# A change to a kernel

A Trainium2 kernel in raw Bass. Each change is traced through the code before it is run; then its result is given, and at the end why.

## The inputs

From the reference program:

~~~python
kernel_name = 'mk_early_fusion_embed_d2_tok_img1024_r4_a4c287'
~~~

The reference program's inputs, by name, type and shape:

~~~text
x: float32 [32, 3, 96, 96]
x_txt: int32 [32, 77]
L0_tok_W: float32 [768, 256]
L0_tok_b: float32 [256]
L0_tok_cls_token: float32 [1, 1, 256]
L0_txt_emb: float32 [8000, 256]
L0_txt_pos_emb: float32 [512, 256]
L0_txt_ln1_g: float32 [256]
L0_txt_ln1_b: float32 [256]
L0_txt_ln2_g: float32 [256]
L0_txt_ln2_b: float32 [256]
L0_txt_ln3_g: float32 [256]
L0_txt_ln3_b: float32 [256]
L0_txt_Wq: float32 [256, 1024]
L0_txt_bq: float32 [1024]
L0_txt_Wk: float32 [256, 1024]
L0_txt_bk: float32 [1024]
L0_txt_Wv: float32 [256, 1024]
L0_txt_bv: float32 [1024]
L0_txt_Wo: float32 [1024, 256]
L0_txt_bo: float32 [256]
L0_txt_W1: float32 [256, 1024]
L0_txt_b1: float32 [1024]
L0_txt_W2: float32 [1024, 256]
L0_txt_b2: float32 [256]
L0_attn_W_qkv: float32 [2048, 256]
L0_attn_conv_w: float32 [2048, 1, 4]
L0_attn_W_z: float32 [1024, 256]
L0_attn_W_b: float32 [16, 256]
L0_attn_W_a: float32 [16, 256]
L0_attn_dt_bias: float32 [16]
L0_attn_A_log: float32 [16]
L0_attn_norm_weight: float32 [64]
L0_attn_W_out: float32 [256, 1024]
L0_ffn_gate_w: float32 [32, 256]
L0_ffn_w_gate_up: float32 [32, 256, 256]
L0_ffn_w_down: float32 [32, 128, 256]
L0_ffn_shared_w_gate_up: float32 [256, 256]
L0_ffn_shared_w_down: float32 [128, 256]
L1_attn_W_in: float32 [256, 1024]
L1_attn_conv_w: float32 [512, 1, 4]
L1_attn_conv_b: float32 [512]
L1_attn_W_xproj: float32 [512, 33]
L1_attn_A_log: float32 [512, 16]
L1_attn_D: float32 [512]
L1_attn_W_out: float32 [512, 256]
L1_ffn_proj: float32 [256, 16]
L1_ffn_C1: float32 [16, 128]
L1_ffn_Win1: float32 [257, 128]
L1_ffn_Wout1: float32 [1024, 128]
L1_ffn_C2: float32 [16, 128]
L1_ffn_Win2: float32 [1025, 128]
L1_ffn_Wout2: float32 [256, 128]
~~~

## The kernel

This version passes the check below. Parts that the changes do not touch are left out, as marked.

~~~python
from contextlib import ExitStack
import concourse.bass as bass
from concourse import mybir
F32 = mybir.dt.float32
I32 = mybir.dt.int32
U32 = mybir.dt.uint32
ALU = mybir.AluOpType
ACT = mybir.ActivationFunctionType
AX_X = mybir.AxisListType.X
B = 32
D = 256
KD = D // 128
NI = 36
NT = 77
S = 1 + NI + NT
# ... lines 16 to 18 left out
H = 16
DH = 64
# ... lines 21 to 28 left out
class Chain:
    def __init__(self, eng, sem):
        self.eng, self.sem, self.n = eng, sem, 0
    def __call__(self, ins):
        self.n += 1
        ins.then_inc(self.sem, 1)
        self.eng.wait_ge(self.sem, self.n)
    def note(self, ins):
        self.n += 1
        ins.then_inc(self.sem, 1)
    def sync(self):
        self.eng.wait_ge(self.sem, self.n)
    def end(self):
        if self.n:
            self.eng.wait_ge(self.sem, self.n)
            self.eng.sem_clear(self.sem)
# ... lines 45 to 47 left out
class Core:
    def __init__(self, nc, ctx, dram):
        self.nc, self.ctx, self.dram = nc, ctx, dram
        self.sem_ctx, self.sems = ctx, []
    def sem(self, name):
        self.sems.append(self.sem_ctx.enter_context(self.nc.semaphore(name)))
        return self.sems[-1]
    def gpsimd_dma_sem(self, name):
        return self.ctx.enter_context(self.nc.semaphore(name))
# ... lines 57 to 68 left out
    def keep(self, name, shape, dt=F32):
        return self.ctx.enter_context(self.nc.sbuf_tensor(name, shape, dt))
def constants(c, rows_x, hid):
# ... lines 72 to 76 left out
    c.after = c.keep("after", [S, S])
    c.before = c.keep("before", [S, S])
# ... lines 79 to 81 left out
    filled, selected, cls_in = c.sem("filled"), c.sem("selected"), c.sem("cls_in")
# ... lines 83 to 112 left out
def image_tokens(c, hid):
# ... lines 114 to 116 left out
    with ExitStack() as ctx:
# ... lines 118 to 122 left out
        patch_in, imgw_in, img_mm, img_ready = (c.sem(n) for n in ("patch_in", "imgw_in", "img_mm", "img_ready"))
        img_out = [c.sem(f"img_out{n}") for n in range(2)]
# ... lines 125 to 158 left out
def text_attention(c, x1d, aT):
# ... lines 160 to 166 left out
    with ExitStack() as ctx:
        def sb(name, shape, dt=F32):
            return ctx.enter_context(nc.sbuf_tensor(name, shape, dt))
# ... lines 170 to 173 left out
        rows = sb("rows", [NT, B], U32)
# ... lines 175 to 181 left out
        ps = ctx.enter_context(nc.psum_tensor("t_ps", [128, 8, 512], F32))
        (tw_in, tok_in, rows_ready, x0_ready, var_ready, rstd_ready, x1_ready, x1_t, xT_ready, qk_mm, qk_ready, s_mm,
         sm_ready, sub_done, exp_done, p_ready, pt_mm, pt_ready, v_mm, v_ready, pv_mm, at_ready, mask_ready, even_mm, t_dve) = (
            c.sem("t_" + n) for n in (
# ... lines 186 to 188 left out
        x1_out = [c.sem(f"t_x1_out{k}") for k in range(2)]
        emb_in = [c.gpsimd_dma_sem(f"emb_in{k}") for k in range(2)]
        TW = 9
        with nc.Block() as block:
# ... lines 193 to 217 left out
            def _(pool):
                def gather(i):
                    if i >= 2:
                        pool.wait_ge(x0_ready, i - 1)
                    pool.indirect_dma_start(out=emb[i % 2][:, :], out_offset=None, in_=dr["L0_txt_emb"],
                                            in_offset=bass.IndirectOffsetOnAxis(ap=rows[:, i:i + 1], axis=0)).then_inc(emb_in[i % 2], 16)
# ... lines 224 to 232 left out
            def _(dve):
# ... lines 234 to 277 left out
                dve.tensor_copy(rows[:, :], tmpf[:, :]).then_inc(rows_ready, 1)
# ... lines 279 to 307 left out
            def _(act):
# ... lines 309 to 314 left out
                def v_read(i):
                    for n in range(2):
# ... lines 317 to 319 left out
                        act.copy(v[i % 2][:, n * 512:(n + 1) * 512], ps[0:NT, 7 - n, :]).then_inc(v_ready, 1)
# ... lines 321 to 323 left out
                def pT_read(i):
                    for b, (lo, hi) in enumerate(HB):
# ... lines 326 to 328 left out
                        act.copy(pT[:, lo:hi, :], ps[0:NT, 3 + b % 2, 0:(hi - lo) * NT].rearrange("p (h t) -> p h t", t=NT)).then_inc(pt_ready, 1)
# ... lines 330 to 456 left out
def text_mlp(c, x1d, aT, hid):
# ... lines 458 to 463 left out
    with ExitStack() as ctx:
        def sb(name, shape, dt=F32):
            return ctx.enter_context(nc.sbuf_tensor(name, shape, dt))
# ... lines 467 to 476 left out
        ps = ctx.enter_context(nc.psum_tensor("m_ps", [128, 8, 512], F32))
        (mw_in, wo_mm, ao_ready, var2_ready, rstd2_ready, var3_ready, rstd3_ready, x3_ready, x3_t, xT_ready, h_mm, gelu_done,
         o_mm, o_ready, x2_ready, m_dve) = (
            c.sem("m_" + n) for n in ("w_in", "wo_mm", "ao_ready", "var2_ready", "rstd2_ready", "var3_ready", "rstd3_ready",
                                      "x3_ready", "x3_t", "xT_ready", "h_mm", "gelu_done", "o_mm", "o_ready", "x2_ready", "dve"))
        x1_in = [c.sem(f"m_x1_in{k}") for k in range(2)]
        out = [c.sem(f"m_out{k}") for k in range(2)]
# ... lines 484 to 498 left out
        with nc.Block() as block:
# ... lines 500 to 591 left out
            def _(act):
                def xT_read(m):
# ... lines 594 to 596 left out
                    for k in range(KD):
                        act.activation(xT[:, k, :], ps[:, 2, k * U:(k + 1) * U], ACT.Identity, bias=o3[:, k:k + 1],
                                       scale=g3[:, k:k + 1]).then_inc(xT_ready, 1)
# ... lines 600 to 659 left out
def prepare(c, hid, xts, gates):
# ... lines 661 to 663 left out
    with ExitStack() as ctx:
        def sb(name, shape, dt=F32):
            return ctx.enter_context(nc.sbuf_tensor(name, shape, dt))
        w_ab, bias, coef = sb("w_ab", [128, KD, 2 * H]), sb("ab_bias", [S, H]), sb("ab_coef", [S, 2 * H])
        hs = [sb(f"g_h{n}", [S, GS, D]) for n in range(2)]
# ... lines 669 to 672 left out
        ps = ctx.enter_context(nc.psum_tensor("g_ps", [128, 6, 512], F32))
        (gw_in, gvar_ready, grstd_ready, gxn_ready, g_t, gxT_ready, ab_mm, ab_read, abs_done, log1p_done, g_dve, g_act) = (
            c.sem(n) for n in ("gw_in", "gvar_ready", "grstd_ready", "gxn_ready", "g_t", "gxT_ready", "ab_mm",
                               "ab_read", "abs_done", "log1p_done", "g_dve", "g_act"))
        h_in = [c.sem(f"g_h_in{n}") for n in range(2)]
        xT_out = [c.sem(f"g_xT_out{n}") for n in range(2)]
        with nc.Block() as block:
            @block.sync
            def _(sp):
                def load(g):
                    sp.dma_start(hs[g % 2][:, :, :], hid[g * GS:(g + 1) * GS].rearrange("b s d -> s b d")).then_inc(h_in[g % 2], 16)
# ... lines 684 to 706 left out
            def _(dve):
# ... lines 708 to 717 left out
                def scale(g):
# ... lines 719 to 754 left out
            def _(act):
                ch = Chain(act, g_act)
                for g in range(GROUPS):
# ... lines 758 to 761 left out
                    act.copy(xT[g % 2][:, :, :], ps[:, 2 * (g % 2):2 * (g % 2) + 2, 0:L]).then_inc(gxT_ready, 1)
# ... lines 763 to 795 left out
class Pair:
    def __init__(self, j, off):
        self.j, self.off = j, off
        self.n = j * 2 + off
        self.par = off % 2
    def shift(self, d):
        return Pair(self.j, self.off + d)
    def sample(self, s):
        return self.n * 2 + s
# ... lines 805 to 810 stand in the diff
    BW, NB = 32, 4
    W = 2 * S
    PAIRS = B // 2
    blocks = [(q, slice(q * BW, min((q + 1) * BW, S)), min(BW, S - q * BW)) for q in range(NB)]
    CHAINS = [(0, 0), (0, 1), (1, 0), (1, 1)]
    VBANK, XBANK = (4, 5, 0, 1), (6, 7, 2, 3)
    nd = nc.dram_tensor("blocks_n", (2, H, NB, BW, BW), F32, kind="Internal").ap()
    ud = nc.dram_tensor("blocks_u", (2, H, NB, BW, BW), F32, kind="Internal").ap()
    vd = nc.dram_tensor("blocks_v", (2, H, NB, BW, BW), F32, kind="Internal").ap()
    HALVES = (slice(0, 2 * BW), slice(2 * BW, S))
    JOINS = [(slice(0, BW), slice(BW, 2 * BW), 0), (slice(2 * BW, 3 * BW), slice(3 * BW, S), BW)]
    with ExitStack() as ctx:
        def sb(name, shape, dt=F32):
            return ctx.enter_context(nc.sbuf_tensor(name, shape, dt))
# ... lines 825 to 827 left out
        taps, gain, qmask = sb("taps", [128, CT, TAPS]), sb("gain", [128, 1]), sb("qmask", [S, S])
        xT, xz = sb("d_xT", [128, KD, W]), sb("d_xz", [128, KD, W])
        raw = sb("raw", [128, CT, 2, TAPS - 1 + S])
        yqk, yv = sb("y_qk", [128, 8, 2, S]), [sb(f"y_v{n}", [128, 8, 2, S]) for n in range(2)]
# ... lines 832 to 835 left out
        ue, tmp = sb("ue", [128, BW, BW]), sb("elim_tmp", [128, 256])
        ut = [sb(f"ut{s}", [S, H, S]) for s in range(2)]
        x, zs = [sb(f"upd{s}", [S, H, DH]) for s in range(2)], [sb(f"join{s}", [S, H, BW]) for s in range(2)]
        sz, on_t = [sb(f"sz{s}", [S, H * DH]) for s in range(2)], [sb(f"on{s}", [128, H * DH]) for s in range(2)]
        on, uet = [t[0:S, :] for t in on_t], on_t[0]
        ms, h = [sb(f"ms{s}", [S, H]) for s in range(2)], [sb(f"d_h{s}", [S, D]) for s in range(2)]
        oT = sb("oT", [128, 8, S])
        ps = ctx.enter_context(nc.psum_tensor("d_ps", [128, 8, 512], F32))
# ... lines 844 to 857 stand in the diff
        INIT = 5
        def hs(g):
            return slice(8 * g, 8 * g + 8)
        def first_turns(iteration):
            iteration(Pair(0, -1), a=False, z=False, d=False)
            iteration(Pair(0, 0), z=False, d=False)
            iteration(Pair(0, 1), d=False)
            iteration(Pair(0, 2))
            iteration(Pair(0, 3))
# ... lines 867 to 872 left out
        with nc.Block() as block:
            @block.sync
            def _(sp):
                def load_x(r):
                    need(sp, qkv_mm, r.n * 8)
                    sp.sem_inc(sp_gate, 1)
                    sp.dma_start(xT[:, :, :], xts[:, :, bass.ds(r.n * W, W)]).then_inc(xT_in, 16)
                def store_h(r, s):
                    sp.wait_ge(h_r, r.n * 2 + s + 1)
                    sp.sem_inc(sp_gate, 1)
                    sp.dma_start(hid[bass.ds(r.sample(s), 1)].rearrange("b s d -> (b s) d"), h[s][:, :]).then_inc(h_out[s], 16)
                def blocks_out(p, s):
                    sp.wait_ge(nt_r, p.n * 8 + 4 * s + 4)
                    sp.sem_inc(sp_gate, 1)
                    if s == 0:
                        need(sp, ue_in, p.n * 16)
                    for q, rows, w in blocks:
                        sp.dma_start(nd[s, :, q, 0:w, 0:w].rearrange("h j i -> j h i"), nt[p.par][s][rows, :, rows]).then_inc(nd_out, 16)
                def iteration(p, a=True, proj=True, z=True, d=True):
                    if d:
                        r = p.shift(-2)
                        for s in range(2):
                            need(sp, h_out[s], r.n * 16)
                            sp.sem_inc(sp_gate, 1)
                            sp.dma_start(h[s][:, :], hid[bass.ds(r.sample(s), 1)].rearrange("b s d -> (b s) d")).then_inc(h_in[s], 16)
                    if a:
                        blocks_out(p, 0)
                    if d:
                        store_h(p.shift(-2), 0)
                    if z:
                        r = p.shift(-1)
                        sp.wait_ge(elim_r, r.n + 1)
# ... lines 905 to 910 stand in the diff
                        sp.sem_inc(sp_gate, 1)
# ... lines 912 to 922 stand in the diff
                    if proj and (not isinstance(p.n, int) or p.n + 2 < PAIRS):
                        load_x(p.shift(2))
                    if a:
                        need(sp, z_mm, p.n * 4)
                        sp.sem_inc(sp_gate, 1)
                        sp.dma_start(xz[:, :, :], xts[:, :, bass.ds(p.n * W, W)]).then_inc(xz_in, 16)
                    if d:
                        store_h(p.shift(-2), 1)
# ... lines 931 to 956 left out
            def _(pool):
                def query_decay(p, t):
                    v, o = divmod(t, 2)
                    s, u = divmod(v, 2)
                    if t == 0:
                        need(pool, o_mm, p.n * 4 - 4)
                    pool.wait_ge(e_r, p.n * 8 + t + 1)
                    pool.wait_ge(qm_r, p.n * 4 + v + 1)
                    pool.tensor_tensor(
                        qd[p.par][s][:, hs(u), :].rearrange("p (a o b) t -> p a o b t", o=2, b=2)[:, :, o],
                        e[o][:, :, :].rearrange("p (a b) t -> p a b t", b=2),
                        qm[u][:, o, :, :].unsqueeze(2).to_broadcast([S, 2, 2, S]), ALU.mult).then_inc(qd_r, 1)
                def clear_x(r, s):
# ... lines 970 to 975 stand in the diff
                def mask_blocks(p):
                    pool.wait_ge(ue_in, p.n * 16 + 16)
                    pool.sem_inc(pool_gate, 1)
                    pool.affine_select(out=ue[:, :, :], in_=ue[:, :, :], compare_op=ALU.is_ge, fill=0.0, base=0,
                                       pattern=[[-1, BW], [1, BW]], channel_multiplier=0).then_inc(sel_r, 1)
                    pool.wait_ge(sel_r, p.n * 2 + 1)
                    pool.sem_inc(pool_gate, 1)
                    pool.affine_select(out=ue[:, :, :], in_=ue[:, :, :], compare_op=ALU.not_equal, fill=-1.0, base=0,
                                       pattern=[[-1, BW], [1, BW]], channel_multiplier=0).then_inc(sel_r, 1)
                def iteration(p, a=True, proj=True, z=True, d=True):
                    r = p.shift(-2)
                    for v in range(4):
                        if a:
                            query_decay(p, 2 * v)
                            query_decay(p, 2 * v + 1)
                        if d and v == 0:
                            gate_power(r, 0)
                            gate_power(r, 1)
# ... lines 994 to 999 stand in the diff
                for s in range(2):
                    pool.memset(ut[s][:, :, :], 0.0).then_inc(d_init, 1)
                    pool.memset(zs[s][:, :, :], 0.0).then_inc(d_init, 1)
                first_turns(iteration)
                with pool.Fori(0, LOOPS) as j:
                    for k in range(2):
                        iteration(Pair(j, 4 + k))
                last_turns(iteration)
            @block.vector
            def _(dve):
                ch = Chain(dve, d_dve)
                def eliminate(r, first, last):
                    if first == 1:
                        dve.wait_ge(sel_r, r.n * 2 + 2)
                    for j in range(first, last):
                        part = tmp[:, 0:j * (BW - 1 - j)].rearrange("p (c i) -> p c i", c=j)
                        ch(dve.tensor_tensor(part, ue[:, j, j + 1:].unsqueeze(1).to_broadcast([128, j, BW - 1 - j]),
                                             ue[:, 0:j, j:j + 1].to_broadcast([128, j, BW - 1 - j]), ALU.mult))
                        step = dve.tensor_tensor(ue[:, 0:j, j + 1:], ue[:, 0:j, j + 1:], part, ALU.subtract)
                        if j == BW - 2:
                            step.then_inc(elim_r, 1)
                        else:
                            ch(step)
                def turn_inverse(r):
                    dve.wait_ge(elim_r, r.n + 1)
# ... lines 1025 to 1040 stand in the diff
                    dve.wait_ge(kq_mm, p.n * 8 + 2 * v + 2)
                    need(dve, qd_r, p.n * 8 + 2 * v - 2)
                    dve.tensor_tensor(qm[u][:, :, :, :], kq[:, :, :, 0, :],
                                      qmask[:, :].unsqueeze(1).unsqueeze(1).to_broadcast([S, 2, 2, S]), ALU.mult).then_inc(qm_r, 1)
                    if v == 0:
                        need(dve, p_mm, p.n * 4 - 4)
                        need(dve, nd_out, p.n * 128 - 128)
# ... lines 1048 to 1057 left out
                def gate_scale(r, s):
                    dve.wait_ge(rms_r, r.n * 2 + s + 1)
# ... lines 1060 to 1062 left out
                    dve.wait_ge(wo_mm, r.n * 2 + s + 1)
                    dve.wait_ge(h_in[s], r.n * 16 + 16)
                    dve.tensor_tensor(h[s][:, :], h[s][:, :], ps[0:S, 6, 0:D], ALU.add).then_inc(h_r, 1)
                def gate_silu(r, n):
                    s, cols = n // 2, slice((n % 2) * 512, (n % 2 + 1) * 512)
# ... lines 1068 to 1074 stand in the diff
                            y = yqk[:, t, :, :] if t < 8 else yv[r.par][:, t - 8, :, :]
                            if k > 1:
                                dve.wait_ge(conv_r, r.n * 48 + 12 * n + 4 * (k - 2) + i + 1)
                            dve.scalar_tensor_tensor(y, raw[:, t, :, k:k + S], taps[:, t, k:k + 1], y, ALU.mult, ALU.add).then_inc(conv_r, 1)
                def silu(r, half):
                    y = yv[r.par] if half else yqk
                    y = y[:, :, :, :].rearrange("p c s t -> p (c s) t")
                    th = raw[:, 8 * half:8 * half + 8, :, TAPS - 1:].rearrange("p c s t -> p (c s) t")
# ... lines 1083 to 1089 left out
                def iteration(p, a=True, proj=True, z=True, d=True):
                    r, done, nxt = p.shift(-1), p.shift(-2), p.shift(1)
# ... lines 1092 to 1113 left out
                    if z:
                        eliminate(r, 20, BW - 1)
# ... lines 1116 to 1118 left out
                    if z:
                        gate_silu(r, 0)
                        gate_silu(r, 1)
                    if a:
                        unit(p, 3)
# ... lines 1124 to 1131 stand in the diff
                        conv(nxt, 2)
                        silu(nxt, 0)
                        conv(nxt, 3)
                    if z:
                        gated(r, 0)
                    if proj:
                        silu(nxt, 1)
# ... lines 1139 to 1154 left out
            def _(act):
# ... lines 1156 to 1166 left out
                def decay_terms(p, v):
                    s, u = divmod(v, 2)
                    for o in range(2):
                        need(act, dec_mm, p.n * 8 + 2 * v + o - 1)
                        for m in range(4):
                            head = 8 * u + 4 * (m // 2) + 2 * o + m % 2
                            last = act.activation(gl[o][:, m, :], c.upto[:, :], ACT.Copy,
                                                  scale=gates[:, bass.ds(p.sample(s), 1), head:head + 1].rearrange("p a h -> p (a h)"))
                        last.then_inc(gl_r, 1)
                def gate_squares(r, s):
                    act.wait_ge(og_r, r.n * 4 + 2 * s + 2)
                    if s == 0:
                        act.wait_ge(vd_out, r.n * 16 + 16)
                    need(act, ot_mm, r.n * 4 + 2 * s - 2)
                    act.activation(on[s][:, :], sz[s][:, :], ACT.Square).then_inc(osq_r, 1)
                def raw_read(r, f):
                    if f == 0:
                        need(act, yy_r, r.n * 2)
                    act.wait_ge(qkv_mm, r.n * 8 + f + 1)
                    act.copy(raw[:, 2 * f:2 * f + 2, :, TAPS - 1:],
                             ps[:, f % 2, 0:2 * W].rearrange("p (c s t) -> p c s t", c=2, s=2)).then_inc(raw_r, 1)
                def first_tap(r, n):
# ... lines 1189 to 1199 stand in the diff
                    act.wait_ge(conv_r, r.n * 48 + 24 * half + 24)
                    act.activation(raw[:, 8 * half:8 * half + 8, :, TAPS - 1:].rearrange("p c s t -> p (c s) t"),
                                   y[:, :, :, :].rearrange("p c s t -> p (c s) t"), ACT.Tanh).then_inc(th_r, 1)
                def gate_tanh(r, n):
                    s = n // 2
                    act.wait_ge(z_mm, r.n * 4 + n + 1)
                    need(act, on_r, r.n * 2 - 1 + s)
                    act.activation(sz[s][:, (n % 2) * 512:(n % 2 + 1) * 512], ps[0:S, n % 2, :], ACT.Tanh).then_inc(thz_r, 1)
                def oT_read(r, s):
                    need(act, wo_mm, r.n * 2 + s)
                    for n in range(2):
                        act.wait_ge(ot_mm, r.n * 4 + 2 * s + n + 1)
                        act.activation(oT[:, 4 * n:4 * n + 4, :], ps[:, 6 + n, 0:4 * S].rearrange("p (k t) -> p k t", k=4),
                                       ACT.Copy, scale=gain[:, :]).then_inc(oT_r, 1)
                def rhs_read(r, q):
                    rows = HALVES[q]
                    for m, (s, g) in enumerate(CHAINS):
                        if q == 0:
                            act.wait_ge(vt_mm, r.n * 4 + m + 1)
                            act.wait_ge(zz_mm, r.n * 4 + m + 1)
# ... lines 1220 to 1225 stand in the diff
                        need(act, t_mm, r.n * 8 - 3 + m)
                        for rows, cols, _ in JOINS:
                            last = act.copy(ut[s][rows, hs(g), cols],
                                            ps[rows, XBANK[m], 256:].rearrange("p (h c) -> p h c", h=8)[:, :, 0:cols.stop - cols.start])
                        last.then_inc(wr_r, 1)
                def x_read(r, q):
                    rows = HALVES[q]
                    for m, (s, g) in enumerate(CHAINS):
                        act.wait_ge(t_mm, r.n * 8 + 4 * q + m + 1)
                        act.copy(x[s][rows, hs(g), :], ps[rows, XBANK[m], :].rearrange("p (h d) -> p h d", h=8)).then_inc(xc_r, 1)
                def iteration(p, a=True, proj=True, z=True, d=True):
                    r, done, nxt = p.shift(-1), p.shift(-2), p.shift(1)
# ... lines 1238 to 1262 left out
                    exps(3)
                    if z:
                        gate_tanh(r, 2)
                        gate_tanh(r, 3)
# ... lines 1267 to 1279 stand in the diff
                        tanh(nxt, 0)
# ... lines 1281 to 1287 stand in the diff
                first_turns(iteration)
                with act.Fori(0, LOOPS) as j:
                    for k in range(2):
                        iteration(Pair(j, 4 + k))
                last_turns(iteration)
            @block.tensor
            def _(pe):
# ... lines 1295 to 1329 left out
                def gate_product(r, n, proj):
# ... lines 1331 to 1335 left out
                    elif proj:
                        pe.wait_ge(raw_r, r.n * 8 + 23 + n)
# ... lines 1338 to 1356 left out
                def values(r, a):
                    pe.wait_ge(yy_r, r.n * 2 + 2)
                    for m, (s, g) in enumerate(CHAINS):
# ... lines 1360 to 1368 left out
                        last.then_inc(vt_mm, 1)
                def join(r, a):
                    for m, (s, g) in enumerate(CHAINS):
                        if m == 0:
                            pe.wait_ge(u_in, r.n * 64 + 64)
# ... lines 1374 to 1378 left out
                        pe.sem_inc(pe_gate, 1)
                        for i in range(8):
                            for _, rows, o in JOINS:
                                last = pe.matmul(ps[rows, XBANK[m], i * BW:(i + 1) * BW], nt[r.par][s][:, 8 * g + i, rows],
                                                 x[s][:, 8 * g + i, o:o + BW], start=True, stop=True)
                        last.then_inc(zz_mm, 1)
# ... lines 1385 to 1391 stand in the diff
                            for rows, cols, _ in JOINS:
                                last = pe.matmul(ps[rows, XBANK[m], 256 + i * BW:256 + i * BW + cols.stop - cols.start],
                                                 zs[s][:, 8 * g + i, :], ut[s][:, 8 * g + i, cols], start=True, stop=True)
                        last.then_inc(ww_mm, 1)
                def solve(r):
                    for q, rows in enumerate(HALVES):
                        if q:
                            for m, (s, g) in enumerate(CHAINS):
                                pe.wait_ge(xc_r, r.n * 8 + m + 1)
                                pe.sem_inc(pe_gate, 1)
                                for i in range(8):
                                    last = pe.matmul(ps[rows, VBANK[m], i * DH:(i + 1) * DH], nt[r.par][s][:, 8 * g + i, rows],
                                                     x[s][:, 8 * g + i, :], start=False, stop=True, skip_group_check=True)
# ... lines 1405 to 1410 stand in the diff
                            pe.sem_inc(pe_gate, 1)
                            for i in range(8):
                                last = pe.matmul(ps[rows, XBANK[m], i * DH:(i + 1) * DH], ut[s][:, 8 * g + i, rows],
                                                 x[s][:, 8 * g + i, :], start=True, stop=True)
                            last.then_inc(t_mm, 1)
                    pe.wait_ge(qd_r, r.n * 8 + 8)
                    for m, (s, g) in enumerate(CHAINS):
# ... lines 1418 to 1422 left out
                def iteration(p, a=True, proj=True, z=True, d=True):
                    r, done, nxt = p.shift(-1), p.shift(-2), p.shift(1)
# ... lines 1425 to 1473 left out
        last = dve.tensor_scalar(xn[:, s, :], slots[:, s, :], mv[:, s, 0:1], rstd[:, s:s + 1], ALU.subtract, ALU.mult)
# ... lines 1475 to 1481 left out
def route(c, slots_all, gates_all, rows_x, hid):
    nc, dr = c.nc, c.dram
    with ExitStack() as ctx:
        def sb(name, shape, dt=F32):
            return ctx.enter_context(nc.sbuf_tensor(name, shape, dt))
# ... lines 1487 to 1499 left out
        ps = ctx.enter_context(nc.psum_tensor("r_ps", [128, 8, 512], F32))
        (rw_in, r_init, rvar, rrstd, rxn, r_t, rxT, r_mm, rth, rh, r_down, radd, wexp_in, wexp, mine_r, cnt_mm, slot_r, r_dve,
         r_gate, r_free) = (
            c.sem("r_" + n) for n in ("w_in", "init", "var_ready", "rstd_ready", "xn_ready", "x_t", "xT_ready", "mm",
# ... lines 1504 to 1506 left out
        hid_in = [c.sem(f"r_hid_in{g}") for g in range(GROUPS)]
        with nc.Block() as block:
# ... lines 1509 to 1520 left out
            def _(pool):
# ... lines 1522 to 1527 left out
                pool.sem_inc(r_free, 2)
                pool.wait_ge(c.zeros_out, 16 * (SLOTS // 2048))
                pool.sem_inc(r_gate, 1)
# ... lines 1531 to 1533 left out
                def scatter(g, p):
                    pool.wait_ge(slot_r, g + 1)
                    pool.sem_inc(r_gate, 1)
# ... lines 1537 to 1542 left out
                    pool.sem_inc(r_free, 1)
# ... lines 1544 to 1619 left out
            def _(act):
                with act.Fori(0, B // GS) as g:
                    act.wait_ge(r_t, g * 2 + 2)
                    act.copy(xT[:, :, :], ps[:, 0:2, 0:GS * S]).then_inc(rxT, 1)
# ... lines 1624 to 1626 left out
                    act.activation(th[:, :], ps[:, 3, 0:GS * S], ACT.Tanh, scale=0.5).then_inc(rth, 1)
# ... lines 1628 to 1661 left out
def experts(c, rows_x, rows_y):
    nc, dr = c.nc, c.dram
    R = CAP // 128
    with ExitStack() as ctx:
        def sb(name, shape, dt=F32):
            return ctx.enter_context(nc.sbuf_tensor(name, shape, dt))
# ... lines 1668 to 1672 left out
        ps = ctx.enter_context(nc.psum_tensor("e_ps", [128, 6, 512], F32))
        e_in = [c.sem(f"e_in{n}") for n in range(2)]
        e_out = [c.sem(f"e_out{n}") for n in range(2)]
        (ezero, ezero_out, e_t, exT, e_gu_mm, eth, eh, e_down_mm, ey, e_dve) = (
            c.sem("e_" + n) for n in ("zero", "zero_out", "x_t", "xT_ready", "gu_mm", "tanh_done", "h_ready", "down_mm",
# ... lines 1678 to 1681 left out
        with nc.Block() as block:
# ... lines 1683 to 1698 left out
            def _(act):
                with act.Fori(0, NE // 2) as j:
                    for n in range(2):
                        e = j * 2 + n
                        act.wait_ge(e_t, e + 1)
                        act.copy(xT[n][:, :, :], ps[:, n, :].rearrange("p (k t) -> p k t", k=KD)).then_inc(exT, 1)
                        act.wait_ge(e_gu_mm, e + 1)
                        act.activation(th[n][:, :], ps[:, 2 + n, 0:CAP], ACT.Tanh, scale=0.5).then_inc(eth, 1)
# ... lines 1707 to 1711 left out
            def _(dve):
                ch = Chain(dve, e_dve)
                for n in range(2):
                    dve.sem_inc(e_out[n], 16)
                dve.sem_inc(e_down_mm, 2)
# ... lines 1717 to 1748 left out
def state_mixer(c, slots_all, gates_all, rows_y):
    nc, dr = c.nc, c.dram
    CT, TAPS, N = 4, 4, 16
    L = GS * S
    with ExitStack() as ctx:
        def sb(name, shape, dt=F32):
            return ctx.enter_context(nc.sbuf_tensor(name, shape, dt))
        w_in, w_x, w_out = sb("s_w_in", [128, KD, 1024]), sb("s_w_x", [128, CT, 2 * N + 1]), sb("s_w_out", [128, CT, D])
        taps, cbias, skip = sb("s_taps", [128, CT, TAPS]), sb("s_cbias", [128, CT]), sb("s_skip", [128, CT])
# ... lines 1758 to 1760 left out
        raw = sb("s_raw", [128, CT, GS, TAPS - 1 + S])
# ... lines 1762 to 1766 left out
        ps = ctx.enter_context(nc.psum_tensor("s_ps", [128, 8, 512], F32))
        (sw_in, s_init, s_row, s_used, svar, srstd, sxn, s_t, sxT, in_mm, sraw, sthz, ssz, sy, sth, syy, xt_mm, sxt, ssm_mm,
         sabs, slog, sbc, bct_mm, sbct, g_mm, sg, y_mm, syz, so_mm, sadd, s_dve, s_act, s_gate) = (
            c.sem("s_" + n) for n in (
# ... lines 1771 to 1776 left out
        with nc.Block() as block:
# ... lines 1778 to 1789 left out
            def _(pool):
                pool.memset(raw[:, :, :, 0:TAPS - 1], 0.0).then_inc(s_init, 1)
                with pool.Fori(0, B // GS) as g:
                    pool.wait_ge(s_row, g + 1)
                    pool.wait_ge(s_used, g + 1)
                    pool.sem_inc(s_gate, 1)
# ... lines 1796 to 1803 left out
            def _(dve):
# ... lines 1805 to 1809 left out
                dve.sem_inc(s_used, 1)
                dve.sem_inc(sadd, 1)
                dve.tensor_copy(row[:, :, :], slots_all[:, 0:GS, :]).then_inc(s_row, 1)
                def add_routed(g):
# ... lines 1814 to 1821 left out
                    dve.sem_inc(s_used, 1)
# ... lines 1823 to 1826 left out
                def mix(g, last_group):
# ... lines 1828 to 1854 left out
                    dve.sem_inc(sbc, 1)
# ... lines 1856 to 1877 left out
            def _(act):
                ch = Chain(act, s_act)
                with act.Fori(0, B // GS) as g:
                    act.wait_ge(s_t, g * 2 + 2)
                    act.copy(xT[:, :, :], ps[:, 0:2, 0:L]).then_inc(sxT, 1)
                    for t in range(CT):
                        act.wait_ge(in_mm, g * 8 + t + 1)
                        act.copy(raw[:, t, :, TAPS - 1:], ps[:, t, 0:L].rearrange("p (s l) -> p s l", s=GS)).then_inc(sraw, 1)
                    for t in range(CT):
                        act.wait_ge(in_mm, g * 8 + 4 + t + 1)
                        act.activation(sz[:, t, :], ps[:, 4 + t, 0:L], ACT.Tanh, scale=0.5).then_inc(sthz, 1)
                    for t in range(CT):
                        act.wait_ge(sy, g * 4 + t + 1)
                        act.activation(th[:, t, :], y[:, t, :], ACT.Tanh, scale=0.5).then_inc(sth, 1)
# ... lines 1892 to 1900 left out
                    act.copy(bcT[:, 2:4, :, :].rearrange("n s q l -> n (s q l)"), ps[0:N, 7, 0:4 * S]).then_inc(sbct, 1)
# ... lines 1902 to 1954 left out
def factorised_mlp(c, out):
    nc, dr = c.nc, c.dram
    E, R, OT = 16, 128, 8
    L = GS * S
    G = B // GS
    with ExitStack() as ctx:
        def sb(name, shape, dt=F32):
            return ctx.enter_context(nc.sbuf_tensor(name, shape, dt))
        w_proj, w_in1, w_out1 = sb("f_proj", [128, KD, E]), sb("f_in1", [128, KD, R]), sb("f_out1", [R, OT * 128])
        w_in2, w_out2, w_c = sb("f_in2", [128, OT, R]), sb("f_out2", [R, D]), sb("f_c", [E, 2, R])
        off = sb("f_off", [R, 2])
# ... lines 1966 to 1969 left out
        zs, rest, sq, mean, meansq, gap, delta, sel = (
            sb("f_" + n, [S, GS, E]) for n in ("zs", "rest", "sq", "mean", "meansq", "gap", "delta", "sel"))
        ks, rk, ones = sb("f_ks", [S, GS, E]), sb("f_rk", [S, GS, E]), sb("f_ones", [S, E])
        top, count, tau, root = (sb("f_" + n, [S, GS]) for n in ("top", "count", "tau", "root"))
# ... lines 1974 to 1976 left out
        ps = ctx.enter_context(nc.psum_tensor("f_ps", [128, 8, 512], F32))
        (fw_in, f_init, fvar, frstd, fxn, f_t, fxT, a_mm, a_read, eva, erst, dlt, rooted, fa, at_mm, faT, g_mm, fg, z1_mm, fz1,
         h_mm, fh, z2_mm, fz2, o_mm, fo, f_dve) = (
            c.sem("f_" + n) for n in (
# ... lines 1981 to 1983 left out
        f_out = [c.sem(f"f_out{n}") for n in range(2)]
# ... lines 1985 to 1987 left out
        with nc.Block() as block:
# ... lines 1989 to 2038 left out
            def _(dve):
# ... lines 2040 to 2116 left out
                def first_gate(i):
# ... lines 2118 to 2121 left out
                    dve.scalar_tensor_tensor(z[:, 0, :], ps[:, 3, 0:L], off[:, 0:1], g[:, 0, :], ALU.add, ALU.mult).then_inc(fz1, 1)
                def second_gate(i):
# ... lines 2124 to 2127 left out
                    dve.scalar_tensor_tensor(z[:, 1, :], ps[:, 2, 0:L], off[:, 1:2], g[:, 1, :], ALU.add, ALU.mult).then_inc(fz2, 1)
# ... lines 2129 to 2162 left out
            def _(act):
                def xT_read(j):
# ... lines 2165 to 2168 left out
                    act.copy(xT[j % 2][:, :, :], ps[:, 0:2, 0:L]).then_inc(fxT, 1)
                def aT_read(i):
# ... lines 2171 to 2173 left out
                    act.copy(aT[:, :], ps[0:E, 4, 0:L]).then_inc(faT, 1)
# ... lines 2175 to 2312 left out
def kernel(**inputs):
# ... lines 2314 to 2317 left out
    dram = {n: nc.dram_tensor(n, a.shape, mybir.dt.from_np(a.dtype), kind="ExternalInput").ap()
# ... lines 2319 to 2322 left out
~~~

## The check

Each version is built for the chip and then run in the instruction-level simulator with its race detector on. The run must end, and the outputs must be finite and agree with the reference within bounds. A version can fail by a data race, a semaphore race, a deadlock, NaN or inf, wrong values, a read of memory that it has not written, or a refusal by the build. The simulator fills memory that was never written with NaN and refuses most reads of bytes that still belong to an earlier tile.

## Change 1, to the kernel above

~~~diff
--- before.py
+++ after.py
@@ -805,6 +805,18 @@
 def need(eng, sem, count):
     if not isinstance(count, int) or count > 0:
         eng.wait_ge(sem, count)
+class Pair:
+    def __init__(self, j, off):
+        self.j, self.off = j, off
+        self.n = j * 2 + off
+        self.par = off % 2
+    def shift(self, d):
+        return Pair(self.j, self.off + d)
+    def sample(self, s):
+        return self.n * 2 + s
+def need(eng, sem, count):
+    if not isinstance(count, int) or count > 0:
+        eng.wait_ge(sem, count)
 def delta_net(c, hid, xts):
     nc, dr = c.nc, c.dram
     CT, TAPS = 16, 4
@@ -844,14 +856,14 @@
         (dw_in, d_init, xT_in, xz_in, nd_zero, nd_out, ue_in, ud_out, ut_in, qkv_mm, raw_r, tap_r, conv_r, th_r, yy_r,
          kq_mm, qm_r, gl_r, dec_mm, e_r, nt_r, qd_r, sel_r, elim_r, z_mm, thz_r, sz_r, vt_mm, p_mm, rc_r, t_mm, xc_r,
          o_mm, og_r, osq_r, ms_r, rms_r, on_r, ot_mm, oT_r, wo_mm, h_r, d_dve, pe_gate, pool_gate, sp_gate, x_clear,
-         uet_r, vd_out, u_in, zz_mm, zs_r, ww_mm, wr_r, x_gap) = (
+         vtap_r, ut_odd_in, uet_r, vd_out, u_in, zz_mm, zs_r, ww_mm, wr_r, x_gap) = (
             c.sem("d_" + s) for s in (
                 "w_in", "init", "xT_in", "xz_in", "blocks_zeroed", "blocks_out", "blocks_in", "inverse_out", "inverse_in",
                 "qkv_mm", "raw_ready", "tap_ready", "conv_steps", "th_ready", "silu_ready", "kq_mm", "qmasked_ready",
                 "gl_ready", "dec_mm", "decay_ready", "nt_ready", "qd_ready", "blocks_masked", "inverse_ready", "z_mm",
                 "thz_ready", "sz_ready", "vt_mm", "p_mm", "rhs_ready", "t_mm", "x_ready", "o_mm", "og_ready", "osq_ready",
                 "ms_ready", "rms_ready", "on_ready", "ot_mm", "oT_ready", "wo_mm", "h_ready", "dve", "pe_gate", "pool_gate", "sp_gate", "x_cleared",
-                "inverse_turned", "turned_out", "turned_in", "join1_mm", "join1_ready", "join2_mm", "join2_ready", "x_gap_cleared"))
+                "vtap_ready", "inverse_odd_in", "inverse_turned", "turned_out", "turned_in", "join1_mm", "join1_ready", "join2_mm", "join2_ready", "x_gap_cleared"))
         h_in = [c.sem(f"d_h_in{s}") for s in range(2)]
         h_out = [c.sem(f"d_h_out{s}") for s in range(2)]
         DW = 7
@@ -905,6 +917,12 @@
                         sp.dma_start(ud.rearrange("s h q c i -> (s h q) (c i)"), ue[:, :, :].rearrange("p c i -> p (c i)")).then_inc(ud_out, 16)
                         sp.wait_ge(uet_r, r.n + 1)
                         sp.dma_start(vd.rearrange("s h q i c -> (s h q) (i c)"), uet[:, :]).then_inc(vd_out, 16)
+                        sp.wait_ge(ud_out, r.n * 16 + 16)
+                        sp.sem_inc(sp_gate, 1)
+                        need(sp, t_mm, r.n * 8)
+                        for s in range(2):
+                            for q, rows, w in blocks[1::2]:
+                                sp.dma_start(ut[s][rows, :, rows], ud[s, :, q, 0:w, 0:w].rearrange("h c i -> c h i")).then_inc(ut_odd_in, 16)
                         sp.wait_ge(vd_out, r.n * 16 + 16)
                         sp.sem_inc(sp_gate, 1)
                         sp.wait_ge(x_clear, r.n * 2 + 2)
@@ -912,11 +930,8 @@
                         for s in range(2):
                             for rows, _, o in JOINS:
                                 sp.dma_start(x[s][rows, :, o:o + BW], vd[s, :, o // 16].rearrange("h i c -> i h c")).then_inc(u_in, 16)
-                        sp.wait_ge(ud_out, r.n * 16 + 16)
-                        sp.sem_inc(sp_gate, 1)
-                        need(sp, t_mm, r.n * 8)
                         for s in range(2):
-                            for q, rows, w in blocks:
+                            for q, rows, w in blocks[0::2]:
                                 sp.dma_start(ut[s][rows, :, rows], ud[s, :, q, 0:w, 0:w].rearrange("h c i -> c h i")).then_inc(ut_in, 16)
                     if a:
                         blocks_out(p, 1)
@@ -970,6 +985,32 @@
                     need(pool, o_mm, r.n * 4 - 2 + 2 * s)
                     pool.sem_inc(pool_gate, 1)
                     pool.memset(x[s][:, :, :], 0.0).then_inc(x_clear, 1)
+                def value_tap(r, n):
+                    pool.wait_ge(raw_r, r.n * 8 + 2 * n + 2)
+                    pool.sem_inc(pool_gate, 1)
+                    need(pool, vt_mm, r.n * 4 - 4)
+                    pool.sem_inc(pool_gate, 1)
+                    for t in range(4 * n, 4 * n + 4):
+                        last = pool.tensor_scalar(yv[r.par][:, t - 8, :, :], raw[:, t, :, 0:S], taps[:, t, 0:1], None, ALU.mult)
+                    last.then_inc(vtap_r, 1)
+                def clear_gap(r, p, a, proj):
+                    if a:
+                        pool.wait_ge(qd_r, p.n * 8 + 8)
+                        pool.sem_inc(pool_gate, 1)
+                    pool.wait_ge(x_clear, r.n * 2 + 2)
+                    pool.sem_inc(pool_gate, 1)
+                    need(pool, rms_r, r.n * 2)
+                    pool.sem_inc(pool_gate, 1)
+                    if proj:
+                        pool.wait_ge(vtap_r, p.n * 2 + 4)
+                        pool.sem_inc(pool_gate, 1)
+                    rows, _, o = JOINS[1]
+                    for s in range(2):
+                        pool.wait_ge(zz_mm, r.n * 4 + 2 * s + 2)
+                        pool.sem_inc(pool_gate, 1)
+                        pool.memset(x[s][rows, :, o:o + BW], 0.0).then_inc(x_gap, 1)
+                    pool.wait_ge(x_gap, r.n * 2 + 2)
+                    pool.sem_inc(pool_gate, 1)
                 def gate_power(r, s):
                     pool.wait_ge(ms_r, r.n * 2 + s + 1)
                     pool.tensor_tensor(ms[s][:, :], ms[s][:, :], c.minus_half[0:S, :], ALU.pow).then_inc(rms_r, 1)
@@ -994,6 +1035,11 @@
                         if z and v == 0:
                             clear_x(p.shift(-1), 0)
                             clear_x(p.shift(-1), 1)
+                    if proj:
+                        value_tap(p.shift(1), 2)
+                        value_tap(p.shift(1), 3)
+                    if z:
+                        clear_gap(p.shift(-1), p, a, proj)
                     if a:
                         mask_blocks(p)
                 pool.memset(raw[:, :, :, 0:TAPS - 1], 0.0).then_inc(d_init, 1)
@@ -1025,16 +1071,6 @@
                     need(dve, ot_mm, r.n * 4 - 2)
                     dve.tensor_copy(uet[:, :].rearrange("p (i c) -> p i c", c=BW),
                                     ue[:, :, :].rearrange("p c i -> p i c")).then_inc(uet_r, 1)
-                def join_read(r):
-                    for m, (s, g) in enumerate(CHAINS):
-                        dve.wait_ge(zz_mm, r.n * 4 + m + 1)
-                        need(dve, ww_mm, r.n * 4 - 3 + m)
-                        for _, rows, _ in JOINS:
-                            last = dve.tensor_copy(zs[s][rows, hs(g), :], ps[rows, XBANK[m], 0:256].rearrange("p (h c) -> p h c", h=8))
-                        last.then_inc(zs_r, 1)
-                    for s in range(2):
-                        rows, _, o = JOINS[1]
-                        dve.memset(x[s][rows, :, o:o + BW], 0.0).then_inc(x_gap, 1)
                 def unit(p, v):
                     s, u = divmod(v, 2)
                     kq = ps[0:S, 2:4, 0:4 * S].rearrange("p o (a q t) -> p o a q t", a=2, q=2)
@@ -1068,7 +1104,10 @@
                     dve.wait_ge(thz_r, r.n * 4 + n + 1)
                     dve.scalar_tensor_tensor(sz[s][:, cols], sz[s][:, cols], 1.0, ps[0:S, n % 2, :], ALU.add, ALU.mult).then_inc(sz_r, 1)
                 def conv(r, n):
-                    dve.wait_ge(tap_r, r.n * 4 + n + 1)
+                    if n < 2:
+                        dve.wait_ge(tap_r, r.n * 2 + n + 1)
+                    else:
+                        dve.wait_ge(vtap_r, r.n * 2 + n - 1)
                     for k in range(1, TAPS):
                         for i in range(4):
                             t = 4 * n + i
@@ -1124,8 +1163,6 @@
                     if z:
                         gate_silu(r, 2)
                         gate_silu(r, 3)
-                    if z:
-                        join_read(r)
                     if proj:
                         conv(nxt, 0)
                         conv(nxt, 1)
@@ -1189,11 +1226,8 @@
                     act.wait_ge(raw_r, r.n * 8 + 2 * n + 2)
                     if n == 0:
                         need(act, kq_mm, r.n * 8)
-                    if n == 2:
-                        need(act, vt_mm, r.n * 4 - 4)
                     for t in range(4 * n, 4 * n + 4):
-                        y = yqk[:, t, :, :] if t < 8 else yv[r.par][:, t - 8, :, :]
-                        last = act.activation(y, raw[:, t, :, 0:S], ACT.Copy, scale=taps[:, t, 0:1])
+                        last = act.activation(yqk[:, t, :, :], raw[:, t, :, 0:S], ACT.Copy, scale=taps[:, t, 0:1])
                     last.then_inc(tap_r, 1)
                 def tanh(r, half):
                     y = yv[r.par] if half else yqk
@@ -1220,6 +1254,13 @@
                         else:
                             act.wait_ge(p_mm, r.n * 4 + m + 1)
                         act.copy(x[s][rows, hs(g), :], ps[rows, VBANK[m], :].rearrange("p (h d) -> p h d", h=8)).then_inc(rc_r, 1)
+                def join_read(r):
+                    for m, (s, g) in enumerate(CHAINS):
+                        act.wait_ge(zz_mm, r.n * 4 + m + 1)
+                        need(act, ww_mm, r.n * 4 - 3 + m)
+                        for _, rows, _ in JOINS:
+                            last = act.copy(zs[s][rows, hs(g), :], ps[rows, XBANK[m], 0:256].rearrange("p (h c) -> p h c", h=8))
+                        last.then_inc(zs_r, 1)
                 def inverse_read(r):
                     for m, (s, g) in enumerate(CHAINS):
                         act.wait_ge(ww_mm, r.n * 4 + m + 1)
@@ -1267,13 +1308,14 @@
                     if proj:
                         decay_terms(nxt, 0)
                         first_tap(nxt, 0)
+                    if z:
+                        join_read(r)
+                    if proj:
                         first_tap(nxt, 1)
                     if z:
                         rhs_read(r, 0)
                         inverse_read(r)
                         x_read(r, 0)
-                    if proj:
-                        first_tap(nxt, 2)
                     if z:
                         rhs_read(r, 1)
                     if proj:
@@ -1281,7 +1323,6 @@
                     if z:
                         x_read(r, 1)
                     if proj:
-                        first_tap(nxt, 3)
                         tanh(nxt, 1)
                 act.wait_ge(dw_in, 16 * DW)
                 act.wait_ge(d_init, INIT + 1)
@@ -1385,7 +1426,7 @@
                 def inverse(r):
                     for m, (s, g) in enumerate(CHAINS):
                         if m == 0:
-                            pe.wait_ge(ut_in, r.n * 128 + 128)
+                            pe.wait_ge(ut_odd_in, r.n * 64 + 64)
                         pe.wait_ge(zs_r, r.n * 4 + m + 1)
                         pe.sem_inc(pe_gate, 1)
                         for i in range(8):
@@ -1405,6 +1446,8 @@
                                 last.then_inc(p_mm, 1)
                         for m, (s, g) in enumerate(CHAINS):
                             if q == 0:
+                                if m == 0:
+                                    pe.wait_ge(ut_in, r.n * 64 + 64)
                                 pe.wait_ge(wr_r, r.n * 4 + m + 1)
                                 pe.wait_ge(x_gap, r.n * 2 + s + 1)
                             pe.wait_ge(rc_r, r.n * 8 + 4 * q + m + 1)
~~~

### Trace

1. Hunks in order.
 - `class Pair`, `need`: identical second copies.
 - Semaphores: `vtap_r`, `ut_odd_in` added with strings "vtap_ready", "inverse_odd_in".
 - SP: `ut` loads split. Blocks `[1::2]` go early on `ut_odd_in`, blocks `[0::2]` stay late on `ut_in`. The `ud_out`/`t_mm` waits move up.
 - Pool: `value_tap` (writes `yv`, reads `raw`, `taps`), `clear_gap` (memset of `x[64:96, :, 32:64]`), both called before `mask_blocks`.
 - DVE: `join_read` and its memset removed; `conv` waits `tap_r` at 2 per pair or `vtap_r`.
 - ACT: `first_tap` for n = 2, 3 removed; `join_read` added (XBANK to `zs`).
 - PE: `inverse` waits `ut_odd_in`; `solve` waits `ut_in`.

2. Name order. The tuple runs `x_clear, vtap_r, ut_odd_in, uet_r`; the strings run "x_cleared", "vtap_ready", "inverse_odd_in", "inverse_turned". They line up. The duplicate definitions behave as the originals.

3. DMA counts. `blocks` has q = 0..3 with rows 0:32, 32:64, 64:96, 96:114 (S = 114). Each half is 2 blocks × 2 samples × 16 = 64. PE waits `r.n * 64 + 64` on both: 64 at r.n = 0, 128 at r.n = 1, 1024 at r.n = 15. Can a later turn's DMAs fill an earlier count? They issue only after `need(sp, t_mm, r.n * 8)`, and those `t_mm` increments follow PE's waits on both semaphores. Each wait asks for the full total.

4. Does `inverse` read an even block before it lands? It reads `ut[s][:, 8 * g + i, cols]` with cols 32:64 and 96:114, all rows. Even blocks fill cols 0:32 and 64:96, so the bytes are disjoint. In cols 32:64, rows 32:64 are the odd block, rows 0:32 hold zeros or the previous turn's join, and the rest is zero from the memset. `zs` is nonzero only at rows 32:64 and 96:114, so the old finite join contributes zero.

5. New overlap: an even DMA into `ut[0:32, :, 0:32]` can be in flight while ACT's `inverse_read` writes `ut[0:32, hs(g), 32:64]`. Same partitions, neighbouring 128-byte runs, no shared byte. The Trainium skill's DMA page mentions read-modify-write for transfers below 512 B, with no statement that neighbouring bytes are lost in SBUF. On byte footprints this is no race. A detector using bounding ranges would object; some doubt remains.

6. `solve` reads `ut[:, ..., 0:64]`, which needs even block 0 and the join. At q = 0, m = 0 it has `pe.wait_ge(ut_in, ...)` and `wr_r`. The q = 1 products come later on PE, behind the same wait. Reuse of `ut` for the next pair is gated by `t_mm` before the odd loads, and SP order puts the even loads after that too.

7. `value_tap` indices. n = 2: t = 8..11 into `yv` 0..3, waiting `raw_r` +6 (f = 0..5 cover t = 0..11). n = 3: t = 12..15, waiting +8. Out and in are both [128, 2, 114], SBUF only, with a [128, 1] fp32 scalar, which Pool may use. Who orders `taps` and Pool's startup memset of `raw[..., 0:3]`? ACT waits `dw_in` and `d_init` before any `raw_r` increment, and Pool waits `raw_r`.

8. Reuse of `yv`. `need(pool, vt_mm, r.n * 4 - 4)`: for pair 2 this is 4, pair 0's four chains; for pair 15 it is 56, pairs 0..13. That is the previous user of the parity. Pairs 0 and 1 skip it. The tanh and SiLU accesses of that user precede `yy_r`, on which `values` waits.

9. `conv` counts. `tap_r` now rises 2 per pair: pair 0 waits 1, 2; pair 1 waits 3, 4. `vtap_r` for n = 2, 3 waits `r.n * 2 + 1` and `+ 2`. Both match. Only the last of four Pool instructions increments; the Trainium skill calls each Q7 strict FIFO, and completion requires all eight cores, so the last completion covers the earlier three. The later overwrite of `raw` by tanh waits for the `conv` counts and hence follows Pool's reads; the next pair's `raw_read` waits `yy_r`.

10. `clear_gap`. It waits `zz_mm` at `r.n * 4 + 2 * s + 2`, so both chains of sample s have read `x`, and the `u_in` DMAs lie before that. It also waits `x_clear`, ordering the earlier Pool memset. Then x_gap rises 2 per turn, and PE's `r.n * 2 + s + 1` is met once each. ACT's `rhs_read(r, 0)` meanwhile writes rows 0:64, other partitions; `rhs_read(r, 1)` waits `p_mm`, which follows `x_gap`.
 The self waits: `qd_r` at `p.n * 8 + 8` was raised by eight `query_decay` calls; `rms_r` at `r.n * 2` by `gate_power(p.shift(-2))`; `vtap_r` at `p.n * 2 + 4` by pair p + 1, total 2(p.n + 2). All are earlier on Pool and gated by the same flags.

11. `join_read` on ACT. Chain m waits `zz_mm` for its own bank and `ww_mm` of the previous turn before overwriting `zs`. PE writes columns 256: of that bank only after `zs_r`, so no bank collision between these two. The `zs` startup memset is behind ACT's `d_init` wait. DVE's neighbouring PSUM reads are banks 0, 1 in `gate_silu`; banks 2, 3 of `unit` precede it. PE's guards in lines 1374 to 1378 are left out but untouched.
 Waits removed with the DVE block: `zz_mm` and `ww_mm`. Following DVE work (`conv`, `silu`) has its own waits through `tap_r`, `vtap_r` and `th_r`. `conv(nxt, 2)` no longer inherits `vt_mm` from ACT, but Pool carries it.

12. Is there a cycle? Pool blocks in `value_tap` until `vt_mm` of pair r, this iteration's `values(r)`. Those need banks 4, 5, 0, 1 and `yy_r` of the last turn. DVE's `gate_silu(r, 2)` and `(r, 3)` precede `conv(nxt, 2)`, and all `query_decay(p)` calls precede `value_tap` on Pool, so `unit(p, 3)` can finish. PE's `join` needs `u_in`, hence SP, hence `x_clear`, issued at v = 0 on Pool. Next, ACT's `join_read` is behind `first_tap(nxt, 0)`, needing `kq_mm` of p, which PE produces from `unit` traffic. Then PE goes on through `inverse` and `solve`, needing Pool's `clear_gap`, whose `zz_mm` comes from PE's earlier `join`.
 ACT's `tanh(nxt, 0)` before `x_read(r, 1)` waits for `conv` 0 and 1, now fed by `first_tap` 0 and 1, the latter before `rhs_read`. `tanh(nxt, 1)` needs `conv` 3, fed by Pool independently of ACT's later work.

13. `mask_blocks(p)` is now later. Its result `sel_r` is used by `eliminate(r, 1, ...)` with r = p in the next iteration, so nothing in this iteration needs it.
 Edge turns: Pair(0, -1) runs only `value_tap` for pair 0, with no `vt_mm` wait. Turns with `proj` or `a` false skip the matching waits in `clear_gap`.

14. SP order. `need(sp, t_mm, r.n * 8)` now precedes the `u_in` loads. It names the previous pair, and `x_clear` already depends on that pair's `o_mm`, which follows its `t_mm` on PE. No new dependence arises.

15. Weighing. Counts, reuse guards and the waits of the moved blocks all close. The riskiest new access is the even `ut` load beside `inverse` and `inverse_read`; the disjoint columns close the latter pair, and `pe.wait_ge(ut_in, r.n * 64 + 64)` closes the reads in `solve`. The left-out PE and ACT lines leave some doubt over a cycle or bank conflict. The forecast is a pass.

Verdict before the run: it passes the check (chance of passing: 79 in 100).

### Result

The version passed the check. It also gave the right result on a Trainium2 chip.

## Why change 1 passed

A near version failed with a data race:

~~~text
RaceCondition: Serialization hazard (Pool instruction with Q7 core 4 writing SBUF partitions 64-79 then Pool instruction with Q7 core 0 writing SBUF partitions 64-79): the earlier instruction is Pool instruction #161 and engine Pool is only synchronized with Pool instructions through #153 when the current instruction issues; two Q7 cores both reading, or both writing, the same 16 SBUF partitions at the same time can corrupt data and hang the Pool engine (seen on trn2 hardware). Make the Pool engine wait for the earlier instruction's completion before it issues the current one.
Earlier instruction:
[cut]
~~~

From that version to this one:

~~~diff
--- before.py
+++ after.py
@@ -994,5 +994,5 @@
                         last = pool.tensor_scalar(yv[r.par][:, t - 8, :, :], raw[:, t, :, 0:S], taps[:, t, 0:1], None, ALU.mult)
                     last.then_inc(vtap_r, 1)
-                def clear_gap(r, p, a):
+                def clear_gap(r, p, a, proj):
                     if a:
                         pool.wait_ge(qd_r, p.n * 8 + 8)
@@ -1002,4 +1002,7 @@
                     need(pool, rms_r, r.n * 2)
                     pool.sem_inc(pool_gate, 1)
+                    if proj:
+                        pool.wait_ge(vtap_r, p.n * 2 + 4)
+                        pool.sem_inc(pool_gate, 1)
                     rows, _, o = JOINS[1]
                     for s in range(2):
@@ -1037,5 +1040,5 @@
                         value_tap(p.shift(1), 3)
                     if z:
-                        clear_gap(p.shift(-1), p, a)
+                        clear_gap(p.shift(-1), p, a, proj)
                     if a:
                         mask_blocks(p)
~~~

The version holds because `clear_gap` makes Pool wait for its own taps before its memset. `JOINS[1]` gives rows 64:96 and `o` = 32, so `pool.memset(x[s][rows, :, o:o + BW], 0.0)` starts at partition 64. Counted from the operand's start, core 0 serves 64-79 there. The `value_tap` instructions start at partition 0, so core 4 serves 64-79. `x` and `yv` are different bytes; the partitions are what collide.

The deciding line is `pool.wait_ge(vtap_r, p.n * 2 + 4)`. Pair p + 1 brings `vtap_r` to 2(p.n + 2), so both new calls are complete.

The near version lacked only that wait under `if proj:`, the `pool_gate` increment after it, and the `proj` argument. Its message has core 4 writing 64-79, then core 0 writing 64-79, with instruction #161 not yet waited for and Pool synchronized only through #153. The gap of eight equals two calls of four taps, so #161 is likely the last tap and the later one a gap memset.

The same-partition rule comes from the message. The GPSIMD page adds that consecutive Pool instructions are no barrier between cores. The final `x_gap` wait likewise guards `mask_blocks`, which starts at partition 0; removing it was not run.

The trace in hindsight. The forecast was right, but the deciding risk was not named. Step 10 recounted the `vtap_r` wait correctly, 2(p.n + 2), yet checked only that it could be met, not what it protects; it also left the last `x_gap` wait's purpose unsaid. Step 15 ranked the even `ut` load first.

Step 11 is loose in "banks 2, 3 of `unit` precede it": read of `gate_silu`, it holds for calls 2 and 3 only, since `unit(p, 3)` stands after `gate_silu(r, 0)` and `gate_silu(r, 1)`. Step 12 is false in "`yy_r` of the last turn": r is `p.shift(-1)` and `silu` runs on `nxt`, so pair r's `yy_r` comes from two turns back. Step 10's "gated by the same flags" does not fit `rms_r`: `gate_power` runs under `d`, while the wait has no `d` test and is skipped at r.n = 0 by its count.

Steps 11 and 12 rested partly on left-out PE and ACT lines. The pass settles the detector's view of step 5's neighbouring columns and, for this run, the doubts about a cycle or bank conflict.

To carry over. When work with a partition start other than 0 is moved onto Pool, map the Q7 cores from each operand's start and check that Pool waits for completion between neighbouring instructions where two cores touch the same 16 partitions, even in different buffers.
